# A change to a kernel

A Trainium2 kernel in raw Bass. Each change is traced through the code before it is run; then its result is given, and at the end why.

## The inputs

From the reference program:

~~~python
kernel_name = 'mk_decoder_preln_d2_seqx_r4_00a3cb'
~~~

The reference program's inputs, by name, type and shape:

~~~text
x: float32 [4, 512, 256]
ctx_1024: float32 [4, 1024, 256]
L0_attn_Wq: float32 [256, 256]
L0_attn_bq: float32 [256]
L0_attn_Wk: float32 [256, 256]
L0_attn_bk: float32 [256]
L0_attn_Wv: float32 [256, 256]
L0_attn_bv: float32 [256]
L0_xattn_gamma_media: float32 [256]
L0_xattn_beta_media: float32 [256]
L0_xattn_gamma_lat: float32 [256]
L0_xattn_beta_lat: float32 [256]
L0_xattn_Wq: float32 [256, 1024]
L0_xattn_bq: float32 [1024]
L0_xattn_Wkv: float32 [256, 2048]
L0_xattn_bkv: float32 [2048]
L0_xattn_Wo: float32 [1024, 256]
L0_xattn_bo: float32 [256]
L0_ffn_w1: float32 [1024, 256]
L0_ffn_conv_w: float32 [1024, 1, 3]
L0_ffn_conv_b: float32 [1024]
L0_ffn_w2: float32 [256, 1024]
L1_attn_Wq: float32 [256, 256]
L1_attn_bq: float32 [256]
L1_attn_Wk: float32 [256, 256]
L1_attn_bk: float32 [256]
L1_attn_Wv: float32 [256, 256]
L1_attn_bv: float32 [256]
L1_attn_Wo: float32 [256, 256]
L1_attn_bo: float32 [256]
L1_xattn_Wq: float32 [256, 256]
L1_xattn_bq: float32 [256]
L1_xattn_Wk: float32 [256, 256]
L1_xattn_bk: float32 [256]
L1_xattn_Wv: float32 [256, 256]
L1_xattn_bv: float32 [256]
L1_xattn_Wo: float32 [256, 256]
L1_xattn_bo: float32 [256]
L1_ffn_Wg: float32 [256, 8]
L1_ffn_bg: float32 [8]
L1_ffn_W1: float32 [8, 256, 256]
L1_ffn_b1: float32 [8, 256]
L1_ffn_W2: float32 [8, 256, 256]
L1_ffn_b2: float32 [8, 256]
~~~

## The kernel

This version passes the check below. Parts that the changes do not touch are left out, as marked.

~~~python
import concourse.bass as bass
import numpy as np
from concourse import mybir
from contextlib import ExitStack
F32 = mybir.dt.float32
F16 = mybir.dt.float16
ALU = mybir.AluOpType
ACT = mybir.ActivationFunctionType
AX = mybir.AxisListType
B, S, D = 4, 512, 256
NCTX = 1024
P = 128
NT = S // P
DC = D // P
HID = 1024
NM = HID // P
XH, XD = 8, 128
XIN = XH * XD
NKV = NCTX + S
KT_TILES = NKV // P
# ... lines 21 to 31 stand in the diff
            ("xo", XH, D), ("sq", DC, D), ("sk", DC, D), ("sv", DC, D), ("so", DC, D),
            ("cq", DC, D), ("cqs", DC, D), ("ck", DC, D), ("cks", DC, D), ("cv", DC, D),
            ("co", DC, D), ("g", DC, NE)]
OFF, _n = {}, 0
for _name, _c, _w in RESIDENT:
# ... lines 37 to 40 left out
assert NW % WCH == 0
# ... lines 42 to 44 left out
for _name, _w in [("abq", DC), ("abk", DC), ("xbq", XH), ("xbk", XH), ("xbv", XH), ("gm", DC),
                  ("bm", DC), ("gl", DC), ("bl", DC), ("cw", 3 * NM), ("cb", NM), ("sbq", DC),
                  ("sbk", DC), ("sbv", DC), ("cbq", DC), ("cbqs", DC), ("cbk", DC),
                  ("cbks", DC), ("cbv", DC), ("b1", NE * DC), ("half", 4), ("round", 1)]:
# ... lines 49 to 58 left out
        self.sem = ctx.enter_context(nc.semaphore(name))
        self.per_batch, self.credit = per_batch, credit
    def at(self, b, n):
        return b * self.per_batch + n + self.credit
class Order:
    def __init__(self, eng, sem):
        self.eng, self.sem, self.n, self.base, self.open = eng, sem, 0, 0, []
# ... lines 66 to 68 left out
    def wait(self, lag=0):
        self.eng.wait_ge(self.sem, self.base + self.n - lag)
    def link(self, ins):
        self.mark(ins)
        self.wait()
# ... lines 74 to 76 left out
    def leave(self, turns):
        n, base, per_turn = self.open.pop()
        assert self.n - n == per_turn, (self.n - n, per_turn)
        self.n, self.base = n + per_turn * turns, base
def decoder(nc, x_dram, ctx_dram, ctxT_dram, w_dram, moe_in, tern_in, col_in, row_in, b2_in, mask_in,
            rope_q_in, rope_k_in, ident_in, ident16_in, out):
    c_ = ExitStack()
    with c_:
        def sb(name, shape, dt=F32):
            return c_.enter_context(nc.sbuf_tensor(name, shape, dt))
        def sig(name, per_batch=0, credit=0):
            return Signal(nc, c_, name, per_batch, credit)
        wh, wl = sb("wh", [P, NW], F16), sb("wl", [P, NW], F16)
        tern = sb("tern", [P, 2, DC * HID], F16)
        x = sb("x", [P, NT, D])
        y = sb("y", [P, NT, D])
        y_pad = (sb("yT_hi", [P, DC, S + 2 * BL], F16), sb("yT_lo", [P, DC, S + 2 * BL], F16))
        yT = tuple(t[:, :, BL:BL + S] for t in y_pad)
        akT_pad = (sb("akT_hi", [P, DC, S + 2 * BL], F16), sb("akT_lo", [P, DC, S + 2 * BL], F16))
        col = sb("col", [P, NCOL])
        row = sb("row", [P, NROW])
        b2 = sb("b2", [NE, D])
        b2h, b2l = sb("b2h", [NE, D], F16), sb("b2l", [NE, D], F16)
        mask = sb("mask", [P, 4, 2 * P])
        rope_q = sb("rope_q", [P, 2, S])
        rope_k = sb("rope_k", [P, 2, NCTX])
        ident = sb("ident", [P, P])
        ident16 = sb("ident16", [P, P], F16)
        ones = sb("ones", [P, P])
        st = sb("st", [P, NT, 6])
        mv = sb("mv", [P, NT, 2])
        ve = sb("ve", [P, NT])
        rstd = sb("rstd", [P, NT])
        quant = sb("quant", [P, 2, 4, NT])
        wsum = sb("wsum", [P, 2])
# ... lines 112 to 121 stand in the diff
        class Layout:
            def __init__(self, at=0):
                self.at = at
            def take(self, shape, dt=F32):
                n = int(np.prod(shape)) * (4 if dt == F32 else 2)
                assert n % 4 == 0 and self.at + n <= ARENA, (self.at, n)
# ... lines 128 to 132 left out
                if len(shape) > 1:
                    v = v.rearrange("p (" + " ".join(names) + ") -> p " + " ".join(names),
                                    **{k: s for k, s in zip(names, shape)})
                return v
            def pair(self, shape):
# ... lines 138 to 140 left out
        est = [lay.pair([2 * EW]) for _ in range(2)]
        tstage = [lay.take([DC * HID]) for _ in range(2)]
        lay = Layout()
        ctx_tok = lay.take([NCTX // P, D])
        cT = lay.pair([DC, NKV])
        heads_at = lay.at
        av = lay.pair([NT + 1, D])
        lay = Layout(heads_at + 4 * NKV)
        aff = lay.take([2, S])
        aqT = lay.pair([DC, S])
# ... lines 151 to 154 left out
        a_pT = lay.pair([8, P])
        assert lay.at <= heads_at + 40 * 1024
        lay = Layout(heads_at)
        kT = [lay.pair([NKV]) for _ in range(2)]
        qT = [lay.pair([S]) for _ in range(2)]
        v = [lay.pair([KT_TILES, P]) for _ in range(2)]
        xp = lay.take([2, NKV])
        xpT = [None, lay.pair([KT_TILES, P])]
        rt_o = lay.take([S])
        oT = lay.pair([XH, S])
        xq = lay.pair([NKV])
        lay = Layout()
        xpT[0] = lay.pair([KT_TILES, P])
        assert lay.at <= 8192
# ... lines 169 to 176 left out
        crT = lay.pair([DC, NCTX])
        dq = lay.pair([DC, S])
        dk = lay.pair([DC, NCTX])
        rt = lay.take([2, 2, S])
        assert lay.at <= 32768
        lay = Layout(32768)
        qs = lay.take([LH // 2, S], F16)
        VW = LD + 1
        v17 = lay.take([NCTX // P, LH, VW])
        o32 = lay.take([2, S])
        assert lay.at <= 57344
        lay = Layout(57344)
        craw = arena[:, lay.at // 4:lay.at // 4 + DC * NCTX].rearrange("p (a b) -> p a b", a=DC)
        pr_ = lay.take([RING, S])
        ks = lay.take([LH // 2, NCTX], F16)
        assert lay.at == 98304
        sh = lay.take([2, 2, P], F16)
# ... lines 194 to 196 left out
        hgT = [lay.pair([DC, S]) for _ in range(2)]
        lg = lay.take([6, NT, NE])
        mT = lay.take([S], F16)
        ps = c_.enter_context(nc.psum_tensor("ps", [P, 8, 512], F32))
# ... lines 201 to 204 left out
        kc_d = nc.dram_tensor("kc_d", (1, LH // 2 * NCTX), F16, kind="Internal").ap()
# ... lines 206 to 233 left out
        g_scale, g_scaled = sig("g_scale", NT), sig("g_scaled", NT)
        g_t, g_quant, gq_t, gq_done = sig("g_t", NT), sig("g_quant", NT), sig("gq_t", NT), sig("gq_done", NT)
        f_mm, f_added = sig("f_mm", NT), sig("f_added", NT)
        lq_mm, lq_q, lq_hi, lq_lo = sig("lq_mm", 4), sig("lq_q", 2), sig("lq_hi", 4), sig("lq_lo", 4)
        cr_hi, cr_lo = sig("cr_hi", DC), sig("cr_lo", DC)
# ... lines 239 to 245 stand in the diff
        lx_mm, lx_added = sig("lx_mm", 2 * NT), sig("lx_added", 2 * NT)
        r_logits, r_onehot, r_oT, r_mT, r_b2 = (sig("r_logits", 1), sig("r_onehot", 1), sig("r_oT", 1),
                                               sig("r_mT", 1), sig("r_b2", 1))
        e_h, e_gelu, e_split, e_y, e_added = (sig("e_h", 2 * NE), sig("e_gelu", 2 * NE),
                                              sig("e_split", NE, 1), sig("e_y", NE), sig("e_added", NE, 1))
        dve_own = sig("dve_own")
        passed = sig("passed")
        def W(name, c, n0, n):
            width = next(w_ for k_, _, w_ in RESIDENT if k_ == name)
# ... lines 255 to 260 left out
        def both(pair, *at):
            return tuple(t[at] for t in pair)
        def rows4(v_, n=NT):
            return v_.unsqueeze(1).to_broadcast([P, n, v_.shape[-1]])
# ... lines 265 to 270 left out
        TILE_BANK = (2, 3, 0, 1)
        XS = float(np.float32(XD ** -0.5))
        PSC = 1024.0
        XO_BANK = (0, 1, 2, 7)
# ... lines 275 to 289 stand in the diff
                        self.z_output.append(z)
# ... lines 291 to 308 stand in the diff
            for signal in (x_out, *ew_out):
                sp.sem_inc(signal.sem, 1)
            consts = [(col, col_in), (row, row_in), (b2, b2_in), (mask, mask_in), (rope_q, rope_q_in),
                      (rope_k, rope_k_in), (ident, ident_in), (ident16, ident16_in)]
            for dst, src in consts:
                sp.dma_start(dst[:], src).then_inc(const_in.sem, 16)
# ... lines 315 to 321 left out
            with sp.Fori(0, 2) as it:
# ... lines 323 to 327 left out
                for s_ in range(2):
                    sp.wait_ge(w_lo.sem, w_lo.at(0, WCH + 2 * it + s_ + 1))
                    alone(sp)
                    for part in range(2):
                        sp.dma_start(ew_d[part, :, bass.ds(it * 4 * EW + s_ * 2 * EW, 2 * EW)],
                                     est[s_][part]).then_inc(ew_out[s_].sem, 16)
# ... lines 334 to 338 left out
            sp.dma_start(kc_d, ks[0:1].rearrange("p a b -> p (a b)")).then_inc(kc_out.sem, 16)
# ... lines 340 to 351 left out
            with sp.Fori(0, B) as b:
# ... lines 353 to 367 left out
                for e in range(2):
                    for part in range(2):
                        r0 = 64 * e + HR + part
                        sp.dma_start(ks[r0:r0 + 1].rearrange("p a b -> p (a b)"), kc_d).then_inc(kc_in.sem, 16)
                sp.dma_start(craw, ctxT_dram[bass.ds(b, 1)].rearrange("b (c p) t -> p (b c) t", p=P)).then_inc(craw_in.sem, 16)
                def send(split, d_, src, n, c, done):
                    sp.wait_ge(split[0].sem, split[0].at(b, split[1]))
                    alone(sp)
                    for part in range(2):
                        sp.dma_start(d_[part, P * c:P * c + P, 0:n], src[part][:, c, 0:n]).then_inc(done.sem, 16)
                def stack(sent, count, d_, heads, n, c):
                    sp.wait_ge(sent.sem, sent.at(b, 16 * count))
                    alone(sp)
                    for r_, part in enumerate((0, 1, 0) if d_ is qd else (0, 0, 1)):
                        for e in range(2):
                            sp.dma_start(heads[64 * e + 16 * r_:64 * e + 16 * r_ + 16, 4 * c:4 * c + 4, 0:n],
                                         d_[part, P * c:P * c + P, 0:n].rearrange("(j e d) t -> e d j t", e=2, d=LD)[e])\
                              .then_inc(qk_in[c].sem, 16)
                def shift_rows(mode, g_):
                    sp.wait_ge(sl_free.sem, sl_free.at(b, mode.slot0 + mode.z_shift[g_] + 1))
# ... lines 388 to 395 stand in the diff
                    send((lq_lo, 2 * c + 2), qd, dq, S, c, q_out)
                    stack(k_out, 2 * c + 2, kd, ks, S, c)
                    stack(q_out, 2 * c + 2, qd, qs, S, c)
                for g_ in range(GROUPS):
                    shift_rows(MODES[0], g_)
# ... lines 401 to 403 left out
                stack(k_out, 6, kd, ks, NCTX, 0)
                send((rp_lo, 4), kd, dk, NCTX, 1, k_out)
                send((rp_lo, 5), qd, dq, S, 0, q_out)
                stack(q_out, 6, qd, qs, S, 0)
                send((rp_lo, 6), qd, dq, S, 1, q_out)
                stack(k_out, 8, kd, ks, NCTX, 1)
                stack(q_out, 8, qd, qs, S, 1)
                for g_ in range(GROUPS):
                    shift_rows(MODES[1], g_)
                    if g_ == 1:
                        sp.wait_ge(lv_mm.sem, lv_mm.at(b, 6))
                        for part in range(2):
                            sp.dma_start(ew[:, part, :], ew_d[part]).then_inc(ew_in.sem, 16)
# ... lines 417 to 421 left out
        def _(pool):
# ... lines 423 to 427 left out
            nc.gpsimd.memset(ks[0:1], 64.0).then_inc(pads_set.sem, 1)
# ... lines 429 to 434 left out
            with pool.Fori(0, B) as b:
# ... lines 436 to 438 left out
                for k in range(9):
# ... lines 440 to 442 left out
                    nc.gpsimd.tensor_tensor(rstd[:], ve[:], col[:, COL["half"]:COL["half"] + NT], ALU.pow)\
# ... lines 444 to 448 left out
        def _(pe):
            mm = nc.tensor.matmul
            pe.sem_inc(y_t.sem, 1)
            def product(out_, pairs):
                last, n = None, len(pairs)
                for k, ((lh, ll), (rh, rl_)) in enumerate(pairs):
                    mm(out_, lh, rh, start=(k == 0), stop=False)
                    mm(out_, lh, rl_, start=False, stop=False)
                    last = mm(out_, ll, rh, start=False, stop=(k == n - 1))
                return last
            def keep_warm(n, bank):
                for _ in range(n):
                    mm(ps[:, bank, :], ident16[:], wh[:, 0:512], start=True, stop=True)
# ... lines 462 to 465 left out
            def transpose_chunk(c, bank):
                for i in range(NT):
                    last = nc.tensor.transpose(ps[:, bank, P * i:P * i + P], y[:, i, P * c:P * c + P], ident[:])
# ... lines 469 to 471 left out
            mm(ps[:, 0, 0:2], ones[:], wsum[:], start=True, stop=True).then_inc(t_all.sem, 1)
# ... lines 473 to 597 left out
            def bitnet(b):
# ... lines 599 to 602 left out
                def early_transposes(m):
                    pe.wait_ge(h_silu.sem, h_silu.at(b, m + 1))
                    for i in range(2):
                        last = nc.tensor.transpose(ps[:, 4 + 2 * i + m // 4, P * (m % 4):P * (m % 4) + P],
                                                   g[:, m, P * i:P * i + P], ident[:])
                        if m == NM - 1:
                            last.then_inc(g_t.sem, 1)
                for m in range(NM):
                    if m >= 2:
                        pe.wait_ge(h_pad.sem, h_pad.at(b, m - 1))
                    for c in range(DC):
                        for part in range(2):
                            last = mm(ps[:, 2 + m % 2, :], tern[:, 0, HID * c + P * m:HID * c + P * m + P],
                                      yT[part][:, c, :], start=(c + part == 0), stop=(c + part == 2))
# ... lines 617 to 621 left out
                for i in range(2, NT):
                    pe.wait_ge(g_scaled.sem, g_scaled.at(b, i - 1))
                    for m in range(NM):
                        last = nc.tensor.transpose(ps[:, 4 + 2 * (i % 2) + m // 4, P * (m % 4):P * (m % 4) + P],
                                                   g[:, m, P * i:P * i + P], ident[:])
                    last.then_inc(g_t.sem, 1)
                for j in range(NT + 1):
# ... lines 629 to 636 left out
                    if j >= 1:
                        i = j - 1
                        pe.wait_ge(gq_done.sem, gq_done.at(b, i + 1))
                        if i >= 2:
                            pe.wait_ge(f_added.sem, f_added.at(b, i - 1))
                        for m in range(NM):
                            last = mm(ps[:, 2 + i % 2, 0:D], gq[:, m, P * i:P * i + P], tern[:, 1, D * m:D * m + D],
                                      start=(m == 0), stop=(m == NM - 1))
# ... lines 645 to 676 stand in the diff
                if kt + j == 0:
                    pe.wait_ge(sh_in.sem, sh_in.at(b, 64 * (GROUPS * mode.m + g_ + 1)))
# ... lines 679 to 695 stand in the diff
                z = mode.z_output[g_]
                pe.wait_ge(sl_free.sem, sl_free.at(b, mode.slot0 + z - 1))
                pe.wait_ge(o_copied.sem, o_copied.at(b, GROUPS * mode.m + g_ + 1))
                for i in range(NT):
                    last = nc.tensor.transpose(ps[:, 2 * (z % 2), P * i:P * i + P], o32[:, g_ % 2, P * i:P * i + P], ident[:])
                last.then_inc(sl_mm.sem, 2)
            def attend(b, m_):
                mode = MODES[m_]
                pe.wait_ge(lv_hi.sem, lv_hi.at(b, (2, 6)[m_]))
                pe.wait_ge(qk_in[0].sem, qk_in[0].at(b, 192 * (m_ + 1)))
# ... lines 706 to 713 stand in the diff
                        if t >= 2:
                            weigh(b, mode, t - 2, half)
                    if t == mode.steps - 2:
                        pe.wait_ge(sl_free.sem, sl_free.at(b, mode.slot0 + mode.n_slots))
                        transpose_chunk(0, 0)
                for t in range(mode.steps - 2, mode.steps):
                    for half in range(2):
                        weigh(b, mode, t, half)
                output_slot(b, mode, GROUPS - 1)
# ... lines 723 to 748 left out
            def rope_product(b, j):
# ... lines 750 to 753 left out
                src = [both(yT, slice(None), c) if j >= 4 else both(crT, slice(None), c, slice(t0, t0 + 512)) for c in range(DC)]
                for s_, name in enumerate((("cq", "cqs") if j >= 4 else ("ck", "cks"))):
                    last = product(ps[:, 4 + 2 * (j % 2) + s_, :], [(W(name, c, P * m, P), src[c]) for c in range(DC)])
# ... lines 757 to 770 left out
            def expert_hidden(b, e, par):
                for m in range(DC):
                    last = product(ps[:, 2 * par + m, :],
                                   [(tuple(ew[:, part, bass.ds(e * EW + D * c + P * m, P)] for part in range(2)),
                                     both(yT, slice(None), c)) for c in range(DC)])
                    last.then_inc(e_h.sem, 1)
            def expert_out(b, e, par):
                pe.wait_ge(e_split.sem, e_split.at(b, e + 1))
                for i in range(NT):
                    last = product(ps[:, 4 + 2 * par + i // 2, D * (i % 2):D * (i % 2) + D],
                                   [(both(hgT[par], slice(None), c, slice(P * i, P * i + P)),
                                     tuple(ew[:, part, bass.ds(e * EW + DC * D + D * c, D)] for part in range(2)))
                                    for c in range(DC)])
                last.then_inc(e_y.sem, 1)
            def routed(b):
# ... lines 786 to 798 left out
                for i in range(NT):
                    last = mm(ps[0:NE, 3, P * i:P * i + P], oh[:, i, 0:NE], ident16[:], start=True, stop=True)
# ... lines 801 to 822 left out
        def _(act):
# ... lines 824 to 952 left out
            def values_hi(b, n, t, bank):
                act.wait_ge(lv_mm.sem, lv_mm.at(b, n + 1))
                A(v17[:, 2 * t:2 * t + 2, :, 0:LD], ps[:, bank, :].rearrange("p (t h d) -> p t h d", t=2, d=LD), ACT.Copy)\
                    .then_inc(lv_hi.sem, 1)
            def attend(b, m_):
                mode = MODES[m_]
# ... lines 959 to 973 stand in the diff
                split_hi(b, 6 + 2 * m_, yT, bias=("sbv", "cbv")[m_], only=(1,))
                if m_ == 0:
                    for j in range(2):
                        rotated_hi(b, j)
# ... lines 978 to 1025 left out
        def _(dve):
            V = nc.vector
            own = Order(dve, dve_own.sem)
            TT, TS_, STT = V.tensor_tensor, V.tensor_scalar, V.scalar_tensor_tensor
            for signal in (w_lo, u_lo, e_added, e_split, rp_lo):
                dve.sem_inc(signal.sem, 1)
            for k in range(2):
                dve.wait_ge(t_in.sem, 32)
                V.tensor_reduce(wsum[:, k:k + 1], tstage[k], AX.X, ALU.add, apply_absolute_value=True).then_inc(t_sum.sem, 1)
            with dve.Fori(0, WCH // 2) as it:
                for s_ in range(2):
                    dve.wait_ge(w_hi.sem, 2 * it + s_ + 1)
                    at = bass.ds((2 * it + s_) * WC, WC)
                    TT(wl[:, at], stage[:, s_, 0:WC], wh[:, at], ALU.subtract).then_inc(w_lo.sem, 1)
            with dve.Fori(0, 2) as it:
                for s_ in range(2):
                    dve.wait_ge(w_hi.sem, WCH + 2 * it + s_ + 1)
                    TT(est[s_][1], stage[:, s_, :], est[s_][0], ALU.subtract).then_inc(w_lo.sem, 1)
            dve.wait_ge(t_all.sem, 1)
            own.link(TS_(mw[:], ps[:, 0, 0:2], 1.0 / (D * HID), 1e-5, ALU.mult, ALU.max))
            own.link(V.reciprocal(msc[:], mw[:]))
            for k in range(2):
                own.link(TS_(tstage[k], tstage[k], msc[:, k:k + 1], ROUND, ALU.mult, ALU.add))
                own.link(TS_(tstage[k], tstage[k], ROUND, -1.0, ALU.subtract, ALU.max))
                TS_(tern[:, k, :], tstage[k], 1.0, None, ALU.min).then_inc(t_done.sem, 1)
            dve.wait_ge(w_hi.sem, WCH + 5)
            own.link(TT(b2l[:], b2[:], b2h[:], ALU.subtract))
            dve.wait_ge(const_in.sem, 16 * 8)
            def stats(src, i):
                own.mark(V.bn_stats(st[:, i, :], src[:, i, :]))
            def moments(b, k, src, first=0):
                for i in range(first, NT):
                    stats(src, i)
                own.wait()
                alone(dve)
                for i in range(NT):
                    own.mark(V.bn_aggr(mv[:, i, :], st[:, i, :]))
                own.wait()
                TS_(ve[:], mv[:, :, 1], 1e-5, None, ALU.add).then_inc(var_ready.sem, 1)
# ... lines 1065 to 1072 left out
            def affine(b, k, aff_k, at=(0, 1)):
                gn, bn = (("gm", "bm"), ("gm", "bm"), ("gl", "bl"))[aff_k]
                for c in range(DC):
                    dve.wait_ge(y_t.sem, y_t.at(b, 2 * k + c + 1))
                    TS_(aff[:, c, :], ps[:, at[c], :], C(gn, c), C(bn, c), ALU.mult, ALU.add).then_inc(aff_done.sem, 1)
# ... lines 1078 to 1089 left out
            def windowed(b):
# ... lines 1091 to 1095 left out
                for j in range(2):
                    dve.wait_ge(a_proj.sem, a_proj.at(b, j + 1))
                    TS_(aff[:, j, :], ps[:, 2 + j, :], C("abq", j), float(D) ** -0.5, ALU.add, ALU.mult).then_inc(a_q.sem, 1)
# ... lines 1099 to 1116 left out
                V.tensor_reduce(nm[:, 0:4], a_s, AX.X, ALU.max, negate=True).then_inc(a_max.sem, 1)
# ... lines 1118 to 1143 left out
            def maxes(b, n, i):
                dve.wait_ge(s_mm.sem, s_mm.at(b, n + 1))
                s_ = banks(3 * (i % 2), 3)
                TS_(s_, s_, -XS, None, ALU.mult, ALU.min, accum_out=nm[:, i:i + 1]).then_inc(s_max.sem, 1)
            def scale_of(b, n, i):
                dve.wait_ge(s_exp.sem, s_exp.at(b, n + 1))
                own.link(V.reciprocal(rs[:, i:i + 1], sums[:, i:i + 1]))
                TS_(rs[:, i:i + 1], rs[:, i:i + 1], PSC, None, ALU.mult).then_inc(s_rs.sem, 1)
            def scaled_lo(b, n, i, reused=True):
# ... lines 1153 to 1155 left out
                STT(xq[1], xp[:, i % 2, :], rs[:, i:i + 1], xq[0], ALU.mult, ALU.subtract).then_inc(s_lo.sem, 1)
            def output_full(b, h):
                dve.wait_ge(o_mm.sem, o_mm.at(b, NT * (h + 1)))
                TS_(rt_o, ps[:, 6, :], 1.0 / PSC, C("xbv", h), ALU.mult, ALU.add).then_inc(o_q.sem, 1)
            def output_lo(b, h):
                dve.wait_ge(o_hi.sem, o_hi.at(b, h + 1))
                TT(oT[1][:, bass.ds(h, 1), :].rearrange("p a n -> p (a n)"), rt_o,
                   oT[0][:, bass.ds(h, 1), :].rearrange("p a n -> p (a n)"), ALU.subtract).then_inc(o_lo.sem, 1)
# ... lines 1164 to 1180 left out
            def latent(b):
# ... lines 1182 to 1206 left out
                TT(x[:, 0:3, :], ps[:, 0:3, 0:D], x[:, 0:3, :], ALU.add).then_inc(xo_added.sem, 1)
                TT(x[:, 3, :], ps[:, 7, 0:D], x[:, 3, :], ALU.add).then_inc(xo_added.sem, 1)
                dve.wait_ge(xo_added.sem, xo_added.at(b, 2))
            def scales(slots, src, scale_of_w=None, ready=None):
                am, ri, sc, iv = (slots[:, r] for r in range(4))
                own.link(V.tensor_reduce(am, src, AX.X, ALU.max, apply_absolute_value=True))
                own.link(TS_(am, am, 1e-5, None, ALU.max))
                own.link(V.reciprocal(ri, am))
                ins = TS_(sc, ri, 127.0, None, ALU.mult)
# ... lines 1216 to 1219 left out
                if scale_of_w is None:
                    own.mark(TS_(iv, am, 1.0 / 127.0, None, ALU.mult))
                else:
                    own.mark(TS_(iv, am, 1.0 / 127.0, scale_of_w, ALU.mult, ALU.mult))
                own.wait()
                return (sc, iv) if ready is None else iv
            def bitnet(b):
                own.link(norm(b, 5, x, y))
                sc, iv = scales(quant[:, 0], y[:])
                for i in range(NT):
                    own.mark(TS_(y[:, i, :], y[:, i, :], sc[:, i:i + 1], ROUND, ALU.mult, ALU.add))
                own.wait()
                own.link(TS_(y[:], y[:], ROUND, 127.0, ALU.subtract, ALU.min))
                for i in range(NT):
                    last = TS_(y[:, i, :], y[:, i, :], -128.0, iv[:, i:i + 1], ALU.max, ALU.mult)
                last.then_inc(y_ready.sem, 1)
                split_lo(b, 4, yT)
                for k in range(3):
                    own.mark(V.memset(hp[:, k, 0:1], 0.0))
                    own.mark(V.memset(hp[:, k, 1 + S:2 + S], 0.0))
                own.wait()
                def tap(m, k):
                    src, dst = hp[:, m % 3, k:k + S], conv[:, m % 2, k, :]
                    if k == 0:
                        dve.wait_ge(h_pad.sem, h_pad.at(b, m + 1))
                        own.mark(TS_(dst, src, C("cw", 3 * m), C("cb", m), ALU.mult, ALU.add))
                        return
                    ins = STT(dst, src, C("cw", 3 * m + k), conv[:, m % 2, k - 1, :], ALU.mult, ALU.add)
# ... lines 1248 to 1264 left out
                def row_scales(i):
                    dve.wait_ge(g_t.sem, g_t.at(b, i + 1))
                    return scales(quant[:, 1, :, i:i + 1], banks(4 + 2 * (i % 2), 2).unsqueeze(1), mw[:, 1:2], g_scale)
                def quantise(i):
                    q = i % 2
                    dve.wait_ge(g_scaled.sem, g_scaled.at(b, i + 1))
                    own.mark(TS_(gt[:, q, :], gt[:, q, :], ROUND, -128.0, ALU.subtract, ALU.max))
# ... lines 1272 to 1274 left out
                    TS_(gi[:, q, :], gt[:, q, :], 127.0, None, ALU.min).then_inc(g_quant.sem, 1)
                def add_tile(j, iv):
                    dve.wait_ge(f_mm.sem, f_mm.at(b, j + 1))
                    STT(x[:, j, :], ps[:, 2 + j % 2, 0:D], iv, x[:, j, :], ALU.mult, ALU.add).then_inc(f_added.sem, 1)
# ... lines 1279 to 1285 left out
                for j in range(1, NT + 1):
                    if j < NT:
                        add_tile(j, ivs[j])
                    dve.wait_ge(f_added.sem, f_added.at(b, j))
# ... lines 1290 to 1329 stand in the diff
                if j >= 2:
                    dve.wait_ge(rp_lo.sem, rp_lo.at(b, j - 1))
                m = j - 4 if j >= 4 else j // 2
                t0 = 512 * (j % 2)
# ... lines 1334 to 1336 left out
                for s_ in range(2):
                    last = STT(r_[:, s_, :], ps[:, 4 + 2 * (j % 2) + s_, :], C(names[s_], m), tab[:, s_, :], ALU.add, ALU.mult)
                last.then_inc(rp_mul.sem, 1)
                if j >= 4:
                    dve.wait_ge(rp_mul.sem, rp_mul.at(b, j + 1))
                    dve.wait_ge(rp_sum.sem, rp_sum.at(b, j))
                    TT(r_[:, 0, :], r_[:, 0, :], r_[:, 1, :], ALU.add).then_inc(rp_sum.sem, 1)
            def rotated_lo(b, j):
# ... lines 1345 to 1347 left out
                TT(lo, rt[:, j % 2, 0, :], hi, ALU.subtract).then_inc(rp_lo.sem, 1)
            def attend(b, m_):
                mode = MODES[m_]
                slots(b, mode, 0, mode.upto(0))
                for t in range(mode.steps):
                    slots(b, mode, mode.upto(2 * t), mode.upto(2 * t + 1))
                    if mode.output_after(2 * t) is not None:
                        outputs(b, mode, mode.output_after(2 * t))
                    slots(b, mode, mode.upto(2 * t + 1), mode.upto(2 * t + 2))
                add_rows(("sbo", "cbo")[m_])
                outputs(b, mode, GROUPS - 1)
# ... lines 1359 to 1361 left out
                for i in range(NT + 1):
                    if i < NT:
                        dve.wait_ge(lx_mm.sem, lx_mm.at(b, NT * m_ + i + 1))
                        TT(x[:, i, :], ps[:, TILE_BANK[i], 0:D], x[:, i, :], ALU.add).then_inc(lx_added.sem, 1)
# ... lines 1366 to 1368 left out
            def self_attention(b):
                norm(b, 6, x, y, NT).then_inc(y_ready.sem, 1)
                split_lo(b, 5, yT)
                V.memset(v17[:, :, :, LD:VW], 1.0).then_inc(ones_set.sem, 1)
                for c in range(DC):
                    dve.wait_ge(lq_hi.sem, lq_hi.at(b, 2 * c + 1))
                    STT(dk[1][:, c, 0:S], ps[:, 2 + 2 * c, :], C("sbk", c), dk[0][:, c, 0:S], ALU.add, ALU.subtract)\
                        .then_inc(lq_lo.sem, 1)
                    dve.wait_ge(lq_mm.sem, lq_mm.at(b, 2 * c + 2))
                    TS_(rt[:, 0, c, :], ps[:, 3 + 2 * c, :], C("sbq", c), LD ** -0.5, ALU.add, ALU.mult).then_inc(lq_q.sem, 1)
                    dve.wait_ge(lq_hi.sem, lq_hi.at(b, 2 * c + 2))
                    TT(dq[1][:, c, :], rt[:, 0, c, :], dq[0][:, c, :], ALU.subtract).then_inc(lq_lo.sem, 1)
                for c in range(DC):
                    dve.wait_ge(cr_hi.sem, cr_hi.at(b, c + 1))
                    TT(crT[1][:, c, :], craw[:, c, :], crT[0][:, c, :], ALU.subtract).then_inc(cr_lo.sem, 1)
# ... lines 1384 to 1399 left out
            def split_hidden(b, e, par):
                dve.wait_ge(e_gelu.sem, e_gelu.at(b, 2 * e + 2))
                own.link(V.tensor_copy(hgT[par][0], hg[:, par, :, :]))
                TT(hgT[par][1], hg[:, par, :, :], hgT[par][0], ALU.subtract).then_inc(e_split.sem, 1)
            def add_expert(b, e, par):
                dve.wait_ge(e_y.sem, e_y.at(b, e + 1))
                for i in range(NT):
                    last = STT(x[:, i, :], ps[:, 4 + 2 * par + i // 2, D * (i % 2):D * (i % 2) + D],
                               lg[:, 4, i, bass.ds(e, 1)], x[:, i, :], ALU.mult, ALU.add)
                last.then_inc(e_added.sem, 1)
                dve.wait_ge(e_added.sem, e_added.at(b, e + 1))
            def routed(b):
# ... lines 1412 to 1414 left out
                own.link(TT(lg[:, 0], ps[:, 2, 0:NT * NE].rearrange("p (t e) -> p t e", t=NT), rows4(R("bg", NE)), ALU.add))
                own.link(V.tensor_reduce(lg[:, 1, :, 0], lg[:, 0], AX.X, ALU.max))
                own.link(TT(lg[:, 2], lg[:, 0], lg[:, 1, :, 0:1].to_broadcast([P, NT, NE]), ALU.is_ge))
# ... lines 1418 to 1420 left out
                V.tensor_copy(lg[:, 5, :, :].bitcast(F16)[:, :, 0:NE], lg[:, 4]).then_inc(r_onehot.sem, 1)
# ... lines 1422 to 1454 left out
    for p_ in range(4):
# ... lines 1456 to 1466 left out
def kernel(**inputs):
# ... lines 1468 to 1483 left out
    cols = [columns(i["L0_attn_bq"]), columns(i["L0_attn_bk"]), columns(i["L0_xattn_bq"]), columns(bkv[:XIN]),
# ... lines 1485 to 1489 left out
    rows = np.concatenate([i["L0_attn_bv"], i["L0_xattn_bo"], i["L1_attn_bo"], i["L1_xattn_bo"], i["L1_ffn_bg"],
# ... lines 1491 to 1505 left out
~~~

## The check

Each version is built for the chip and then run in the instruction-level simulator with its race detector on. The run must end, and the outputs must be finite and agree with the reference within bounds. A version can fail by a data race, a semaphore race, a deadlock, NaN or inf, wrong values, a read of memory that it has not written, or a refusal by the build. The simulator fills memory that was never written with NaN and refuses most reads of bytes that still belong to an earlier tile.

## Change 1, to the kernel above

~~~diff
--- before.py
+++ after.py
@@ -21,11 +21,13 @@
 LH, LD = 16, 16
 HR = 48
 SR = HR + 2
-GROUPS = 4
+WIDTHS = (1, 2, 2, 2, 1)
+PAIR0 = (0, 1, 3, 5, 7)
+GROUPS = len(WIDTHS)
 LEAD = 5
 RING = 12
 NE = 8
-OWN_PER_BATCH = 199
+OWN_PER_BATCH = 203
 BL = 64
 ROUND = 1.5 * 2.0 ** 23
 RESIDENT = [("aq", DC, D), ("ak", DC, D), ("av", DC, D), ("xq", DC, XIN), ("xkv", DC, 2 * XIN),
@@ -112,10 +114,10 @@
         mw = sb("mw", [P, 2])
         msc = sb("msc", [P, 2])
         nm = sb("nm", [P, 8])
-        nmx = sb("nmx", [P, 2, 2, 2, 2, NT])
+        nmx = sb("nmx", [P, 2, 2, 4 * NT])
         sums = sb("sums", [P, 4])
         rs = sb("rs", [P, 4])
-        rl = sb("rl", [P, NT, LH // GROUPS])
+        rl = sb("rl", [P, NT, 4])
         warm = sb("warm", [P, 4])
         ARENA = 97 * 1024
         arena = sb("arena", [P, ARENA // 4])
@@ -239,7 +241,7 @@
         rp_mm, rp_mul, rp_sum, rp_hi, rp_lo = sig("rp_mm", 6), sig("rp_mul", 6), sig("rp_sum", 6), sig("rp_hi", 6), sig("rp_lo", 6, 1)
         lv_mm, lv_hi = sig("lv_mm", 6), sig("lv_hi", 6)
         ones_set = sig("ones_set", 1)
-        sl_mm, sl_free, nm_done = sig("sl_mm", 2 * 112), sig("sl_free", 110), sig("nm_done", GROUPS)
+        sl_mm, sl_free, nm_done = sig("sl_mm", 2 * 116), sig("sl_free", 114), sig("nm_done", GROUPS)
         sh_in = sig("sh_in", 2 * GROUPS * 64)
         b_mm, b_exp, pv_mm = sig("b_mm", 192), sig("b_exp", 192), sig("pv_mm", 8 * 48)
         o_copied = sig("o_copied", 2 * GROUPS)
@@ -275,15 +277,16 @@
         class Mode:
             def __init__(self, m, nch, slot0, mm0, tile0):
                 self.m, self.nch, self.nkt = m, nch, 4 * nch
-                self.slot0, self.mm0, self.tile0, self.step0 = slot0, mm0, tile0, tile0 // 4
-                self.per_group, self.n_scores, self.steps = 8 * nch, 32 * nch, 16 * nch
-                self.tiles = 64 * nch
+                self.slot0, self.mm0, self.tile0 = slot0, mm0, tile0
+                self.n_scores, self.tiles, self.steps = 32 * nch, 64 * nch, GROUPS * self.nkt
+                self.ends = [NT * nch * (p_ + w) for p_, w in zip(PAIR0, WIDTHS)]
+                self.step_of = [t for t in range(self.steps) for _ in range(2 * WIDTHS[t // self.nkt])]
                 z, self.z_score, self.z_shift, self.z_output = 0, [], [], []
                 for t in range(-1, 2 * self.steps):
                     for a in range(self.upto(t) if t >= 0 else 0, self.upto(t + 1)):
                         self.z_score.append(z)
                         z += 1
-                        if a and a % self.per_group == 0 or a == self.n_scores - 1:
+                        if self.closes(a) is not None:
                             self.z_shift.append(z)
                             z += 1
                     if t >= 0 and self.output_after(t) is not None:
@@ -291,18 +294,32 @@
                         z += 1
                 self.z_output.append(z)
                 self.n_slots = z
+            def closes(self, a):
+                return GROUPS - 1 if a == self.n_scores - 1 else self.ends.index(a) if a in self.ends else None
             def output_after(self, half):
                 t = half // 2
                 return t // self.nkt - 1 if half % 2 == 0 and t > self.nkt and t % self.nkt == 2 else None
-            def upto(self, t):
-                return min(self.n_scores, self.per_group + LEAD + t)
+            def upto(self, half):
+                if half >= 2 * self.steps:
+                    return self.n_scores
+                g_, r = divmod(half, 2 * self.nkt)
+                following = NT * self.nch * WIDTHS[g_ + 1] if g_ + 1 < GROUPS else 0
+                return min(self.n_scores, self.ends[g_] + LEAD + -(-r * following // (2 * self.nkt)))
             def part(self, a):
-                g_, r = divmod(a, self.per_group)
-                pp, r = divmod(r, NT * self.nch)
+                pair, r = divmod(a, NT * self.nch)
+                g_ = max(k for k in range(GROUPS) if PAIR0[k] <= pair)
                 i, ch = divmod(r, self.nch)
-                return g_, pp, i, ch
-        MODES = [Mode(0, 1, 0, 0, 0), Mode(1, 2, 39, 40, 64)]
-        assert [m.n_slots for m in MODES] == [39, 71]
+                return g_, pair, i, ch
+            def first_tile(self, t):
+                g_, kt = divmod(t, self.nkt)
+                return 2 * (self.nkt * PAIR0[g_] + kt * WIDTHS[g_])
+            def tiles_until(self, t):
+                return self.first_tile(t) + 2 * WIDTHS[t // self.nkt]
+        def nm_view(g_, ch):
+            w = WIDTHS[g_]
+            return nmx[:, g_ % 2, ch, 0:8 * w].rearrange("p (e c i) -> p e c i", e=2, c=w)
+        MODES = [Mode(0, 1, 0, 0, 0), Mode(1, 2, 41, 42, 64)]
+        assert [m.n_slots for m in MODES] == [41, 73], [m.n_slots for m in MODES]
         block = c_.enter_context(nc.Block())
         @block.sync
         def _(sp):
@@ -388,8 +405,8 @@
                     alone(sp)
                     for e in range(2):
                         for part in range(2):
-                            r0 = 64 * e + HR + part
-                            sp.dma_start(qs[r0:r0 + 1, 2 * g_:2 * g_ + 2, :], sh[8 * e:8 * e + 8, g_ % 2, part, :])\
+                            r0, p0, w = 64 * e + HR + part, PAIR0[g_], WIDTHS[g_]
+                            sp.dma_start(qs[r0:r0 + 1, p0:p0 + w, :], sh[4 * w * e:4 * w * e + 4 * w, g_ % 2, part, :])\
                               .then_inc(sh_in.sem, 16)
                 for c in range(DC):
                     send((lq_lo, 2 * c + 1), kd, dk, S, c, k_out)
@@ -645,32 +662,31 @@
                         last.then_inc(f_mm.sem, 1)
             def score_slot(b, mode, a):
                 z = mode.z_score[a]
-                g_, pp, i, ch = mode.part(a)
-                if a == 2 * mode.per_group:
+                g_, pair, i, ch = mode.part(a)
+                if pair == 4 and i + ch == 0:
                     pe.wait_ge(qk_in[1].sem, qk_in[1].at(b, 192 * (mode.m + 1)))
                 if z >= 2:
                     pe.wait_ge(sl_free.sem, sl_free.at(b, mode.slot0 + z - 1))
                 for e in range(2):
                     rows = slice(64 * e, 64 * e + HR)
-                    mm(ps[:, 2 * (z % 2) + e, :], qs[rows, 2 * g_ + pp, P * i:P * i + P],
-                       ks[rows, 2 * g_ + pp, 512 * ch:512 * ch + 512], start=True, stop=True).then_inc(sl_mm.sem, 1)
+                    mm(ps[:, 2 * (z % 2) + e, :], qs[rows, pair, P * i:P * i + P],
+                       ks[rows, pair, 512 * ch:512 * ch + 512], start=True, stop=True).then_inc(sl_mm.sem, 1)
             def shift_slot(b, mode, g_):
                 z = mode.z_shift[g_]
-                last = mode.z_score[(g_ + 1) * mode.per_group - 1]
+                last = mode.z_score[mode.ends[g_] - 1]
                 if mode.nch == 2:
                     pe.wait_ge(nm_done.sem, nm_done.at(b, g_ + 1))
                 pe.wait_ge(sl_free.sem, sl_free.at(b, mode.slot0 + max(z - 1, last + 1)))
-                mm(ps[0:16, 2 * (z % 2), 0:P], nmx[:, g_ % 2, 0].rearrange("p e c i -> p (e c i)"), ident[:],
+                mm(ps[0:8 * WIDTHS[g_], 2 * (z % 2), 0:P], nmx[:, g_ % 2, 0, 0:8 * WIDTHS[g_]], ident[:],
                    start=True, stop=True).then_inc(sl_mm.sem, 2)
             def slots(b, mode, a0, a1):
                 for a in range(a0, a1):
                     score_slot(b, mode, a)
-                    if a and a % mode.per_group == 0:
-                        shift_slot(b, mode, a // mode.per_group - 1)
-                    if a == mode.n_scores - 1:
-                        shift_slot(b, mode, GROUPS - 1)
+                    if mode.closes(a) is not None:
+                        shift_slot(b, mode, mode.closes(a))
             def turned_scores(b, mode, t, j):
-                n, g_, kt = 4 * t + j, t // mode.nkt, t % mode.nkt
+                g_, kt = divmod(t, mode.nkt)
+                n = mode.first_tile(t) + j
                 pp, e = divmod(j, 2)
                 if t + j + mode.m == 0:
                     pe.wait_ge(kc_in.sem, kc_in.at(b, 64))
@@ -679,17 +695,17 @@
                 if n >= 3:
                     pe.wait_ge(b_exp.sem, b_exp.at(b, mode.tile0 + n - 2))
                 rows = slice(64 * e, 64 * e + SR)
-                mm(ps[:, 4 + n % 3, :], ks[rows, 2 * g_ + pp, P * kt:P * kt + P], qs[rows, 2 * g_ + pp, :],
+                mm(ps[:, 4 + n % 3, :], ks[rows, PAIR0[g_] + pp, P * kt:P * kt + P], qs[rows, PAIR0[g_] + pp, :],
                    start=True, stop=True).then_inc(b_mm.sem, 1)
             def weigh(b, mode, t, half):
                 g_, kt = t // mode.nkt, t % mode.nkt
                 if half == 0:
-                    pe.wait_ge(b_exp.sem, b_exp.at(b, mode.tile0 + 4 * t + 4))
+                    pe.wait_ge(b_exp.sem, b_exp.at(b, mode.tile0 + mode.tiles_until(t)))
                     if kt == 0 and g_:
                         pe.wait_ge(o_copied.sem, o_copied.at(b, GROUPS * mode.m + g_))
                 cols = slice(S // 2 * half, S // 2 * half + S // 2)
-                for j in range(4):
-                    mm(ps[32 * j:32 * j + VW, 7, cols], v17[:, kt, 4 * g_ + j, :], pr_[:, (4 * t + j) % RING, cols],
+                for j in range(2 * WIDTHS[g_]):
+                    mm(ps[32 * j:32 * j + VW, 7, cols], v17[:, kt, 2 * PAIR0[g_] + j, :], pr_[:, (mode.first_tile(t) + j) % RING, cols],
                        start=(kt + half == 0), stop=(kt == mode.nkt - 1 and half == 1), skip_group_check=True)\
                         .then_inc(pv_mm.sem, 1)
             def output_slot(b, mode, g_):
@@ -706,8 +722,9 @@
                 slots(b, mode, 0, mode.upto(0))
                 for t in range(mode.steps):
                     for half in range(2):
-                        for j in range(2):
-                            turned_scores(b, mode, t, 2 * half + j)
+                        if half < WIDTHS[t // mode.nkt]:
+                            for j in range(2):
+                                turned_scores(b, mode, t, 2 * half + j)
                         slots(b, mode, mode.upto(2 * t + half), mode.upto(2 * t + half + 1))
                         if mode.output_after(2 * t + half) is not None:
                             output_slot(b, mode, mode.output_after(2 * t + half))
@@ -959,15 +976,15 @@
                 if m_ == 0:
                     act.wait_ge(cr_lo.sem, cr_lo.at(b, DC))
                 def copy_output(g_):
-                    act.wait_ge(pv_mm.sem, pv_mm.at(b, 8 * (mode.step0 + (g_ + 1) * mode.nkt)))
+                    act.wait_ge(pv_mm.sem, pv_mm.at(b, 2 * (mode.tile0 + mode.tiles_until((g_ + 1) * mode.nkt - 1))))
                     A(o32[:, g_ % 2, :], ps[:, 7, :], ACT.Copy).then_inc(o_copied.sem, 1)
                 for n in range(mode.tiles):
-                    g_, past = divmod(n - 4 * 2, 4 * mode.nkt)
-                    if g_ >= 1 and past == 0:
-                        copy_output(g_ - 1)
+                    t = mode.step_of[n]
+                    if n == mode.first_tile(t) and mode.output_after(2 * t) is not None:
+                        copy_output(mode.output_after(2 * t))
                     act.wait_ge(b_mm.sem, b_mm.at(b, mode.tile0 + n + 1))
                     if n >= RING:
-                        act.wait_ge(pv_mm.sem, pv_mm.at(b, 8 * (mode.step0 + (n - RING) // 4 + 1)))
+                        act.wait_ge(pv_mm.sem, pv_mm.at(b, 2 * (mode.tile0 + mode.tiles_until(mode.step_of[n - RING]))))
                     A(pr_[:, n % RING, :], ps[:, 4 + n % 3, :], ACT.Exp).then_inc(b_exp.sem, 1)
                 split_hi(b, 6 + 2 * m_, yT, bias=("sbv", "cbv")[m_], only=(0,))
                 copy_output(GROUPS - 1)
@@ -1290,40 +1307,39 @@
                     stats(x, j - 1)
             def max_slot(b, mode, a):
                 z = mode.z_score[a]
-                g_, pp, i, ch = mode.part(a)
+                g_, pair, i, ch = mode.part(a)
                 dve.wait_ge(sl_mm.sem, sl_mm.at(b, 2 * (mode.mm0 + z + 1)))
-                V.tensor_reduce(nmx[:, g_ % 2, ch, :, pp, i], ps[:, 2 * (z % 2):2 * (z % 2) + 2, :], AX.X, ALU.max, negate=True)\
+                V.tensor_reduce(nm_view(g_, ch)[:, :, pair - PAIR0[g_], i], ps[:, 2 * (z % 2):2 * (z % 2) + 2, :], AX.X, ALU.max, negate=True)\
                     .then_inc(sl_free.sem, 1)
-                if mode.nch == 2 and (a + 1) % mode.per_group == 0:
+                if mode.nch == 2 and a + 1 in mode.ends:
                     dve.wait_ge(sl_free.sem, sl_free.at(b, mode.slot0 + z + 1))
-                    both_ch = nmx[:, g_ % 2].rearrange("p k e c i -> p k (e c i)")
-                    TT(both_ch[:, 0], both_ch[:, 0], both_ch[:, 1], ALU.min).then_inc(nm_done.sem, 1)
+                    n = 8 * WIDTHS[g_]
+                    TT(nmx[:, g_ % 2, 0, 0:n], nmx[:, g_ % 2, 0, 0:n], nmx[:, g_ % 2, 1, 0:n], ALU.min).then_inc(nm_done.sem, 1)
             def shift_split(b, mode, g_):
                 z, n = mode.z_shift[g_], GROUPS * mode.m + g_
                 if n >= 2:
                     dve.wait_ge(sh_in.sem, sh_in.at(b, 64 * (n - 1)))
                 dve.wait_ge(sl_mm.sem, sl_mm.at(b, 2 * (mode.mm0 + z + 1)))
-                src = ps[0:16, 2 * (z % 2), 0:P]
-                own.link(TS_(sh[0:16, g_ % 2, 0, :], src, 1.0 / 64.0, None, ALU.mult))
-                STT(sh[0:16, g_ % 2, 1, :], src, 1.0 / 64.0, sh[0:16, g_ % 2, 0, :], ALU.mult, ALU.subtract)\
+                rows = 8 * WIDTHS[g_]
+                src = ps[0:rows, 2 * (z % 2), 0:P]
+                own.link(TS_(sh[0:rows, g_ % 2, 0, :], src, 1.0 / 64.0, None, ALU.mult))
+                STT(sh[0:rows, g_ % 2, 1, :], src, 1.0 / 64.0, sh[0:rows, g_ % 2, 0, :], ALU.mult, ALU.subtract)\
                     .then_inc(sl_free.sem, 1)
             def slots(b, mode, a0, a1):
                 for a in range(a0, a1):
                     max_slot(b, mode, a)
-                    if a and a % mode.per_group == 0:
-                        shift_split(b, mode, a // mode.per_group - 1)
-                    if a == mode.n_scores - 1:
-                        shift_split(b, mode, GROUPS - 1)
+                    if mode.closes(a) is not None:
+                        shift_split(b, mode, mode.closes(a))
             def outputs(b, mode, g_):
                 z = mode.z_output[g_]
                 if g_:
                     dve.wait_ge(sl_free.sem, sl_free.at(b, mode.slot0 + mode.z_output[g_ - 1] + 1))
                 dve.wait_ge(sl_mm.sem, sl_mm.at(b, 2 * (mode.mm0 + z + 1)))
-                o = ps[:, 2 * (z % 2), :].rearrange("p (i j d) -> p i j d", i=NT, j=LH // GROUPS)
-                own.link(V.reciprocal(rl[:], o[:, :, :, LD]))
-                d0 = D // GROUPS * g_
-                TT(y[:, :, d0:d0 + D // GROUPS].rearrange("p i (j d) -> p i j d", d=LD), o[:, :, :, 0:LD],
-                   rl[:].unsqueeze(3).to_broadcast([P, NT, LH // GROUPS, LD]), ALU.mult)\
+                n, d0 = 2 * WIDTHS[g_], 2 * LD * PAIR0[g_]
+                o = ps[:, 2 * (z % 2), :].rearrange("p (i j d) -> p i j d", i=NT, j=4)[:, :, 0:n, :]
+                own.link(V.reciprocal(rl[:, :, 0:n], o[:, :, :, LD]))
+                TT(y[:, :, d0:d0 + LD * n].rearrange("p i (j d) -> p i j d", d=LD), o[:, :, :, 0:LD],
+                   rl[:, :, 0:n].unsqueeze(3).to_broadcast([P, NT, n, LD]), ALU.mult)\
                     .then_inc((sl_free if g_ < GROUPS - 1 else y_ready).sem, 1)
             def rotate(b, j):
                 dve.wait_ge(rp_mm.sem, rp_mm.at(b, j + 1))
~~~

### Trace

1. The hunks, in order.
 - Constants: `WIDTHS`, `PAIR0`, `GROUPS` 4→5, `OWN_PER_BATCH` 199→203.
 - `nmx` is flattened to [P,2,2,16] and `rl` to [P,NT,4]. Both keep their size.
 - `sl_mm` becomes 2*116 and `sl_free` 114.
 - `Mode`: `ends`, `step_of`, `closes`, `upto`, `part`, `first_tile`, plus `nm_view`.
 - SP: the `sh`→`qs` DMA shapes.
 - PE: score, shift, turned and weigh indices, and a skipped half for width 1.
 - ACT: the `pv_mm` counts and the trigger of `copy_output`.
 - DVE: max, shift split and outputs over variable widths.

2. Slot totals. `ends` = 4,12,20,28,32 in mode 0 and 8,24,40,56,64 in mode 1. `output_after` fires at t=6,10,14,18 (nkt=4) and t=10,18,26,34 (nkt=8), then one last output. Slots are 32+5+5=42 and 64+5+5=74. The last output index is therefore 41 or 73, matching the assert. `sl_mm` is 2*(42+74)=2*116. The last output of each mode increments `y_ready`, so `sl_free` is 41+73=114, with slot0=41 and mm0=42. All agree.

3. Is `upto` monotone, and do the three walks agree? In mode 0, `upto(0)`=9, group 0 at r=7 gives 16, group 1 starts at 17, and group 2 at r=7 gives 32, capped afterwards. In mode 1, group 0 goes 13..28, then 29, ending at 64. PE does `slots(upto(h), upto(h+1))` and then the output. DVE does the even half, then `outputs`, then the odd half. `Mode` counts z in that order. Every end is passed before its group is turned (group 1 needs a=12, reached inside group 0), so each shift comes in time.

4. Own count: each additional group adds one `own.link` in `shift_split` and one in `outputs`. Over two modes that is 4, hence 203.

5. Maxima layout. `nm_view` is (e c i) with c=w. `pair - PAIR0[g_]` and i select [P,2], as the reduction yields. The transpose of 8w columns gives rows 4w*e+4c+i. The DMA takes `sh[4*w*e:4*w*e+4*w]`, which is 4w*128 = w*512 elements, the size of `qs[r0:r0+1, p0:p0+w, :]`. For w=1 that is 512 against 512. `shift_slot` waits for `last + 1` frees, and in mode 1 for `nm_done` g_+1, so no value of the group is missing.

6. Does the odd group count break the `g_ % 2` buffers across modes? Mode 0 group 4 (n=4) and mode 1 group 0 (n=5) both use `sh[:,0]`. The wait for n=5 is `64 * (n - 1)`=256, which covers only n=0..3. The n=4 DMA is not covered by that line. However, PE waited `64 * (GROUPS * mode.m + g_ + 1)`=320 before turning group 4, then issued its products and the last `output_slot`. DVE's `outputs` of group 4 waits for that slot's `sl_mm`, before mode 1 starts. The chain orders the reuse. For n=6 the wait is 320 and for n=7 it is 384; both cover the last user. `o32[:,0]` meets the same parity change: mode 1's first copy waits on `pv_mm` increments issued after mode 0's final transposes. `nmx` is rewritten by DVE only after the shift product that reads it has signalled.

7. Group 2 straddles chunks (pairs 3 and 4). Scores wait for `qk_in[1]` at `pair == 4 and i + ch == 0`, and SP stacks both chunks before either shift loop, so no wait cycle arises. Could mode 1's `stack(k_out, 6, kd, ks, NCTX, 0)` overwrite pair 3 while mode 0 still reads it? Score 31 is issued at group 2, kt=3, half 0, after that half's `turned_scores` j=0,1, which are pair 3's last. SP waits for the group 4 shift that follows score 31. TensorE matmuls complete in program order, so pairs 0..3 are finished. Pair 4's remaining products concern chunk 1, which is stacked only after `rp_lo` 6. Lines 401-403 are left out.

8. Tile numbers. `first_tile(t)` gives, in mode 0, 0,2,4,6 for group 0 and 8,12,16,20 for group 1; the last step is 62. `step_of` has 2*4*8=64 entries. Each weigh step adds 4w to `pv_mm`, so twice `tiles_until` is the right count; group 0 complete is 16. `b_exp` for weighing waits on `tiles_until(t)`, covering exactly the tiles read.

9. Ring deadlock? ACT's tile n waits for the step of n-12. Step 6 (tiles 16..19) needs steps 2 and 3, weighed by PE at steps 4 and 5. Step 10 (tiles 32..35) needs tiles 20..23, step 7, weighed at step 9. In width-1 tails, 12 tiles reach further back still. PE turns tile n after exp n-3, so it never needs a weigh it has yet to issue.

10. Output copy. At t=6 ACT waits for `pv_mm` through step 3, weighed at PE step 5. PE's turned half 0 at step 6 needs only tiles before `first_tile(6)`, so it reaches `output_slot`, whose `o_copied` wait ACT meets. `weigh` of step 4 follows, waiting `o_copied` 1. Bank 7 is therefore not rewritten under the copy.

11. Width 1 writes only strips 0 and 1 of bank 7, yet ACT copies all 128 partitions. Are partitions 64..127 unwritten in batch 0? Rows 17..31 of each strip were already copied at all 512 columns without being written by `weigh`, and `ps[:, 7, 0:D]` in `latent` shows an earlier user covering all partitions on columns 0..255. The printed transposes of `bitnet` for i=3 write columns 256..511 too, at full height. The stale columns after the transpose are dropped by `[:, :, 0:n, :]`. Each quadrant has its own `start`, and per the Trainium skill's PSUM page that clear acts per bank × quadrant, so the first half clears and the second overwrites as intended.

12. Outputs. `d0` = 32*PAIR0 and n*16 columns fill 0..255 exactly. `v17` heads `2 * PAIR0[g_] + j` match (pp,e). `transpose_chunk(0, 0)` at step 18 waits for 41 frees, i.e. group 3's output in slot 40. Columns 0..127 (pairs 0..3) lie in groups 0..2 and are complete. The last output slots, 41 and 73, are odd and use bank 2, so bank 0 is left alone.

13. No fault follows from the printed lines. The riskiest new accesses are the reuse of `sh[:,0]` across modes, closed by PE's `sh_in` wait and DVE's `sl_mm` wait in `outputs`, and the copy of unused strips of bank 7. Left-out lines keep some doubt. The forecast is a pass.

Verdict before the run: it passes the check (chance of passing: 86 in 100).

### Result

The version failed with a semaphore race.

~~~text
SemaphoreRace: SP (I-347) increments semaphore 188:sh_in from 256 to 272 and is not ordered after PE (I-3161)'s wait for it >= 256, which can be met by SP (I-339) (incremented it to 208), SP (I-340) (incremented it to 224), SP (I-341) (incremented it to 240), SP (I-342) (incremented it to 256) and also by SP (I-340) (incremented it to 224), SP (I-341) (incremented it to 240), SP (I-342) (incremented it to 256) and this update: on hardware the wait may pass after either.
~~~

## Trying a fix

`sh_in` rises by 64 per group: I-339 to I-342 end group 3's share at 256, and I-347 opens group 4's. PE's wait for 256 precedes turning group 3. I-347 is ordered after neither that wait nor the four increments. A group's shift must therefore follow PE's wait for the previous group. In mode 0 the new `upto` gives 20 + 5 + 7 = 32 at half 23, so score 31 and shift 4 are issued in half 22, while group 3 is first turned in half 24. Even `ends[3] + LEAD` is 33: the last group has four scores, fewer than `LEAD`. Holding back the last score until half 24 restores the order in all three walks. Mode 1 has 61 of 64 there, and the other groups' shifts come in time.

~~~diff
--- before.py
+++ after.py
@@ -305,5 +305,6 @@
                 g_, r = divmod(half, 2 * self.nkt)
                 following = NT * self.nch * WIDTHS[g_ + 1] if g_ + 1 < GROUPS else 0
-                return min(self.n_scores, self.ends[g_] + LEAD + -(-r * following // (2 * self.nkt)))
+                held = 1 if half <= 2 * self.nkt * (GROUPS - 2) else 0
+                return min(self.n_scores - held, self.ends[g_] + LEAD + -(-r * following // (2 * self.nkt)))
             def part(self, a):
                 pair, r = divmod(a, NT * self.nch)
~~~

In mode 0 `upto(24)` becomes 31 and `upto(25)` 32, so PE waits for 256 before it issues score 31 and shift 4; DVE and SP follow that shift. No output falls between halves 22 and 24, so every slot number, parity and total stays. Group 4's rows are still requested before step 16 needs them, so no wait cycle appears. The remaining risk is a second fault hidden so far, such as the unused strips of bank 7. Chance of passing: 85 in 100.

The patched version passed the check.

The run confirms the forecast of a pass; the patched version was not run on a chip. The patch cures the fault: shift 4 now follows PE's wait for group 3, so its DMAs cannot supply increments to that wait. It gives up two halves of lookahead for the last score and shift 4 of mode 0. The widths and mode 1's order stay. The sentence "A group's shift must therefore follow PE's wait for the previous group" is too strict: a wait of SP for `sh_in` at 256 before group 4's DMAs would order them after the four counted increments, which is also safe. That version was not run.

## Why change 1 failed

An increment that a wait did not count, but that can help to meet it in place of a counted one, is safe only when it is ordered after that wait or after the increments that the wait counted. The message reports a breach of this rule, and the Trainium skill's DMA page reports stale reads when in-flight DMAs share a semaphore. By that page a chip could read unlanded shift rows in `qs`; not run.

In the four-group kernel shift 3 came at t=9, after PE's 192 wait at t=8.

The trace in hindsight. Step 6 went wrong by omission. Of the `sh_in` waits it asked only whether `sh` could be overwritten, and closed on the order of the buffer's reuse. It used `64 * (GROUPS * mode.m + g_ + 1)`=320 as proof that group 4 had landed. That holds, because n=5 is issued only after that wait. It never asked of group 3's 256 whether group n+1 could already be incrementing the same semaphore.

Step 3 called each shift in time, "so each shift comes in time", checking only for lateness, not earliness.

Step 7 held the decisive number: "Score 31 is issued at group 2, kt=3, half 0", which is t=11. Group 3's wait is at t=12, and `closes` fires shift 4 on that score. DVE's `64 * (n - 1)` is 192 for n=4, so it does not hold n=4 back until n=3 has landed. In mode 1 shift 4 comes at t=26, after the t=24 wait; the patched version gives mode 0 the same order.

Step 13's "No fault follows from the printed lines" is therefore false: the waits that show the crossing are printed.

To carry over. When a change reshapes group sizes or lookahead in a software pipeline, list for each semaphore that several rounds increment when round n+1 is issued and when the consumer waits for round n. If n+1 can be issued first, and nothing orders its increments after those of round n, reaching the count that ends round n does not prove that n has landed.
